# A change to a kernel

A Trainium2 kernel in raw Bass. Each change is traced through the code before it is run; then its result is given, and at the end why.

## The inputs

From the reference program:

~~~python
kernel_name = 'mk_adaln_d1_jaxref_r4_ee8f5a'
_drawn_inputs = setup_inputs
def setup_inputs(seed: int=0):
    np.random.seed(seed)
    _w = jnp.asarray
    def _L0_attn_setup():
        import jax, jax.numpy as jnp
        import numpy as np
        DIM = 256
        HEADS = 16
        HEAD_DIM = DIM // HEADS
        SCALE = float(HEAD_DIM ** (-0.25))
        ROPE_BASE = 10000.0
        def apply_rope(x):
            B, N, H, D = x.shape
            half = D // 2
            inv_freq = 1.0 / ROPE_BASE ** (jnp.arange(half, dtype=jnp.float32) / half)
            freqs = jnp.arange(N, dtype=jnp.float32)[:, None] * inv_freq[None, :]
            cos = jnp.cos(freqs)[None, :, None, :].astype(x.dtype)
            sin = jnp.sin(freqs)[None, :, None, :].astype(x.dtype)
            x1, x2 = (x[..., :half], x[..., half:])
            return jnp.concatenate([x1 * cos - x2 * sin, x1 * sin + x2 * cos], axis=-1)
        key = jax.random.key(seed)
        k1, k2, k3 = jax.random.split(key, 3)
        x = jax.random.normal(k1, (4, 1024, DIM), dtype=jnp.float32)
        w_qkv = jax.random.normal(k2, (DIM, 3 * DIM), dtype=jnp.float32) * 0.02
        w_out = jax.random.normal(k3, (DIM, DIM), dtype=jnp.float32) * 0.02
        return {'x': x, 'w_qkv': w_qkv, 'w_out': w_out}
    _L0_attn_in = _L0_attn_setup()
    def _L0_ffn_setup():
        import jax, jax.numpy as jnp
        import numpy as np
        B, S, D, H, E = (2, 512, 256, 1024, 8)
        key = jax.random.key(seed)
        k0, k1, k2, k3 = jax.random.split(key, 4)
        x = jax.random.normal(k0, (B, S, D), dtype=jnp.float32)
        router_w = jax.random.normal(k1, (E, D), dtype=jnp.float32) * 0.02
        w1 = jax.random.normal(k2, (E, D, H), dtype=jnp.float32) * 0.02
        w2 = jax.random.normal(k3, (E, H, D), dtype=jnp.float32) * 0.02
        return {'x': x, 'router_w': router_w, 'w1': w1, 'w2': w2}
    _L0_ffn_in = _L0_ffn_setup()
    _L0_c = _w((lambda *s: np.random.randn(*s).astype(np.float32) * 0.05)(8, 256))
    _L0_wmod = _w((lambda *s: np.random.randn(*s).astype(np.float32) * 0.05)(256, 6 * 256) * 256 ** (-0.5))
    _d = {'L0_attn_x': _L0_attn_in['x'], 'L0_attn_w_qkv': _L0_attn_in['w_qkv'], 'L0_attn_w_out': _L0_attn_in['w_out'], 'L0_ffn_router_w': _L0_ffn_in['router_w'], 'L0_ffn_w1': _L0_ffn_in['w1'], 'L0_ffn_w2': _L0_ffn_in['w2'], 'L0_c': _L0_c, 'L0_wmod': _L0_wmod}
    _x0 = _d['L0_attn_x']
    _d['L0_attn_x'] = jax.random.normal(jax.random.fold_in(jax.random.key(seed), 1), (8, 512, 256), dtype=_x0.dtype)
    del _x0
    return _d
def setup_inputs(seed=0):
    import zlib
    import numpy as np
    out = dict(_drawn_inputs(seed))
    spreads = {}
    factors = {'L0_attn_w_qkv': 8.0,
     'L0_attn_w_out': 8.0,
     'L0_ffn_router_w': 3.299,
     'L0_ffn_w1': 2.946,
     'L0_ffn_w2': 2.867,
     'L0_c': 2.839,
     'L0_wmod': 2.832}
    for name, (base, spread) in spreads.items():
        noise = np.random.default_rng([zlib.crc32(name.encode()), seed]).standard_normal(out[name].shape)
        drawn = base * np.exp(spread * noise) if base else spread * noise
        out[name] = jnp.asarray(drawn.astype(out[name].dtype))
    for name, factor in factors.items():
        out[name] = (out[name] * factor).astype(out[name].dtype)
    return out
~~~

## The kernel

This version passes the check below. Parts that the changes do not touch are left out, as marked.

~~~python
from contextlib import ExitStack
import numpy as np
import concourse.bass as bass
from concourse import mybir
ALU = mybir.AluOpType
ACT = mybir.ActivationFunctionType
AX_X = mybir.AxisListType.X
F32 = mybir.dt.float32
F16 = mybir.dt.float16
BF16 = mybir.dt.bfloat16
I32 = mybir.dt.int32
U32 = mybir.dt.uint32
P = 128
B, S, D = 8, 512, 256
NH, HD = 16, 16
E, H = 8, 1024
KT = D // P
MT = H // P
CPB = S // P
NC = B * CPB
T = B * S
VW = HD + 1
# ... lines 23 to 26 left out
CUT = PIECE // 2
MAXB = (2 * T + E * (P - 1)) // P
UC = 8
TB = -(-MAXB // UC) * UC
LN_EPS = 1e-5
MASKED = -1e30
DEN_MIN = 1e-6
# ... lines 34 to 108 stand in the diff
GB = 8
TG = 8
AHEAD = 5
SHARE_AHEAD = 1
SOON = 28
# ... lines 114 to 118 left out
        self.pairs = self.b * (unroll // 2) + self.c // 2
# ... lines 120 to 125 left out
def wait(eng, sem, value, most=None):
    if isinstance(value, int):
        if most is not None:
            value = min(value, most)
        if value <= 0:
            return
    eng.wait_ge(sem, value)
def adaln_block(nc, x, w_qkv, w_out, router_w, w1, w2, c_in, wmod, rope_cos, rope_sin, out):
    ctx = ExitStack()
    with ctx:
        def sb(name, shape, dt=F32):
            return ctx.enter_context(nc.sbuf_tensor(name, shape, dt))
        def sem(name):
            return ctx.enter_context(nc.semaphore(name))
        bank = [ctx.enter_context(nc.psum_tensor(f"bank{i}", [P, 512], F32)) for i in range(3)]
        hidden = [ctx.enter_context(nc.psum_tensor(f"hidden{g}", [P, 2, 512], F32)) for g in range(2)]
        bank += [hidden[g][:, i, :] for g in range(2) for i in range(2)]
        bank.append(ctx.enter_context(nc.psum_tensor("bank7", [P, 512], F32)))
# ... lines 144 to 147 left out
        w1s = [[[sb(f"w1{part}_k{k}_{g}", [P, E * CUT], F16) for g in range(2)] for k in range(KT)]
# ... lines 149 to 152 left out
        ident16 = sb("ident16", [P, P], F16)
        mask_row = sb("mask_row", [P, 2, P], BF16)
        later = sb("later", [P, 2, P // 2], BF16)
        upto = sb("upto", [P, P], F16)
        ones = sb("ones", [P, P], F16)
        minus_half = sb("minus_half", [P, 2])
# ... lines 159 to 164 stand in the diff
        am_flat = am[:, :, :, :].rearrange("p g o n -> p (g o n)")
        wo_b = am_flat[:, 0:4 * D]
        mod_t = sb("mod_t", [P, 2 * KT * B])
        mod_g, mod_gb = am_flat[:, 4 * D:6 * D], am_flat[:, 6 * D:8 * D]
        mod_b = sb("mod_b", [P, 4 * D])
        logits = sb("logits", [P, E, NC])
        xt = sb("xt", [P, 2 * CPB * D])
        st = sb("st", [P, 2, 6])
        mv = sb("mv", [P, 2, 2])
        var = sb("var", [P, 2])
# ... lines 175 to 181 stand in the diff
        v16 = sb("v16", [P, CPB, 2, NH, VW], F16)
        stacks = sb("stacks", [P, 2 * STACK + 3 * HD], F16)
        qst, kst = (stacks[:, q * STACK:(q + 1) * STACK].rearrange("p (h c d) -> p h c d", h=NH, c=4) for q in range(2))
        by_stack = stacks[:, 0:2 * STACK].rearrange("p (q h c) -> p q h c", q=2, c=4 * HD)
        highs, nothing = by_stack[:, :, :, 0:HD], by_stack[:, :, :, 3 * HD:4 * HD]
        lows = stacks[:, HD:2 * STACK + 3 * HD].rearrange("p (q n) -> p q n", q=2)[:, :, 0:STACK].rearrange(
# ... lines 188 to 192 left out
        state = sb("state", [P, 2, 2, NH * VW], F16)
        den = sb("den", [P, NH])
        attn = sb("attn", [P, D])
        aT = sb("aT", [P, D])
        x1 = sb("x1", [P, 2, D])
        h2 = sb("h2", [P, 2, D])
        h2T = sb("h2T", [P, D])
# ... lines 200 to 234 left out
            for part in parts:
                if g < part.shape[1] // (n * TG):
                    return part[:, g * n * TG:(g + 1) * n * TG].rearrange("p (n t) -> p n t", t=TG)
                g -= part.shape[1] // (n * TG)
        def late(t, lo, n, rows=P):
# ... lines 240 to 245 stand in the diff
        mod_s = (late(w2s[3], 0, 4 * D, B), late(w1s[1][0][0], 0, 2 * D, B))
        iota_i = late(w2s[3], 1152, P).bitcast(I32)
        tile_i = late(w2s[3], 1280, NC).bitcast(I32)
        rev_i = late(w2s[3], 1344, E * NC).bitcast(I32)
        cT = late(w2s[3], 1312, KT * B).rearrange("p (k b) -> p k b", k=KT)
        gate_s = late(w1s[1][0][0], 512, 2 * D, B).rearrange("p (q n) -> p q n", q=2)
# ... lines 252 to 259 left out
        chosen_flat = halves16[:, 768:1024]
        totals = flat[:, 1024:1152].bitcast(F16).rearrange("p (k n) -> p k n", k=2)
        odds = flat[:, 1280:1792].rearrange("p (k n) -> p k n", k=2)
        odds4 = odds.rearrange("p k (u n) -> p k u n", u=2)
        odd_sum = flat[:, 1792:2048].rearrange("p (k n) -> p k n", k=2)
# ... lines 265 to 271 stand in the diff
        s_modb = sem("s_modb")
        s_modg = sem("s_modg")
        s_gb = sem("s_gb")
        s_modgb = sem("s_modgb")
        s_w = [sem("s_w0"), sem("s_w1")]
# ... lines 277 to 282 stand in the diff
        s_act = sem("s_act")
        s_modr = sem("s_modr")
        s_ms = sem("s_ms")
        b_ = counters("b_", "block tile")
        c_ = counters("c_", "gi gs xh xl xT xTe hA hB lA lB sA sB gA gB glA glB y yl ys yw")
        s_g = [sem(f"s_g{q}") for q in range(GB)]
        s_h = [sem(f"s_h{q}") for q in range(GB)]
        s_shares = sem("s_shares")
        s_sc = sem("s_sc")
# ... lines 292 to 312 left out
        def steps_a(step, order, after={}, closing=None):
# ... lines 314 to 329 left out
        def piece(a, part, half):
            if a.c < KT:
                return w1s[part][a.c][half][:, bass.ds(a.b * CUT, CUT)].rearrange("p (m n) -> p m n", m=2)
            return w2s[2 * (a.c - KT) + half][:, bass.ds(a.b * 2 * CUT, 2 * CUT)].rearrange(
                "p (m q n) -> p m q n", m=2, q=2)[:, :, part, :]
        def staged(a, half):
            return stage[:, a.p, half * CUT:(half + 1) * CUT].rearrange("p (m n) -> p m n", m=2)
# ... lines 337 to 345 left out
        marks = {}
# ... lines 347 to 350 left out
        MOD_BANK = {1: 5, 2: 6}
        PE_C, PE_MOD_A, PE_MOD, PE_TOTAL, PE_RANK, PE_TABLE = 1, 2, 3, 4, 5, 6
        @block.vector
        def _(dve):
# ... lines 355 to 377 left out
            def mean_var(m, k, ready, done):
                wait(dve, a_[ready], m.n + 1)
                if m.n > CLOSING - k * NORM2:
                    wait(dve, a_["nb"], m.n + k * NORM2)
                v.bn_aggr(mv[:, k, :], st[:, k, :]).then_inc(a_[done], 1)
            def steadied(m):
                wait(dve, a_["mv"], m.n + 1, NC)
                wait(dve, a_["mv2"], m.n - NORM2 + 1)
                wait(dve, a_["rs"], m.n)
                v.tensor_scalar(var[:, :], mv[:, :, 1], LN_EPS, None, ALU.add).then_inc(a_["ve"], 1)
            def offset(m):
                wait(dve, a_["rs"], m.n + 1)
                wait(dve, a_["xn"], m.n, NC)
# ... lines 391 to 396 stand in the diff
                    wait(dve, a_["mv"], m.n)
                stats(x_slot(m), 0, "st")
            def first_modulation():
                dve.wait_ge(s_pe, PE_MOD_A)
# ... lines 401 to 421 stand in the diff
                    dve.wait_ge(s_ld["cos"], 16)
                    dve.wait_ge(s_ld["sin"], 16)
                wait(dve, a_["exp"], m.n)
# ... lines 425 to 430 stand in the diff
                v.tensor_tensor(rb[:, :].rearrange("p (h o d) -> p h o d", o=2, d=half_d), qk[:, :, ::-1, :],
                                sin_t[:, m.c:m.c + 1, :, :].broadcast_to([P, 2 * NH, 2, half_d]), ALU.mult)\
                    .then_inc(a_["rope"], 1)
            def features(m):
                wait(dve, a_["exp"], m.n + 1)
                v.scalar_tensor_tensor(out=feat[:, :], in0=feat[:, :], scalar=1.0, in1=rb[:, :],
                                       op0=ALU.min, op1=ALU.add).then_inc(a_["f"], 1)
            def scores_low(m, g):
                wait(dve, a_[f"sh{g}"], m.n + 1)
                v.scalar_tensor_tensor(out=amlo[:, g, :, :], in0=hidden[1][:, :, :], scalar=0.0,
                                       in1=amhi[:, g, :, :], op0=ALU.max, op1=ALU.subtract)\
                    .then_inc(a_[f"sl{g}"], 1)
            def state_low(m):
# ... lines 444 to 446 left out
                for u in range(2):
                    last = v.tensor_tensor(own(state[:, m.p, 1, :], u), own(bank[4][:, 0:NH * VW], u),
# ... lines 449 to 451 left out
            def denominator(m):
                wait(dve, a_["pv1"], m.n + 1)
                wait(dve, a_["at"], m.n)
                v.tensor_scalar(den[:, :], sums[:, :, HD], DEN_MIN, None, ALU.max).then_inc(a_["den"], 1)
            def reciprocal(m):
                wait(dve, a_["den"], m.n + 1)
                v.reciprocal(den[:, :], den[:, :]).then_inc(a_["rec"], 1)
            def quotient(m):
                wait(dve, a_["rec"], m.n + 1)
                wait(dve, a_["aT"], m.n)
                v.tensor_tensor(attn[:, :].rearrange("p (h d) -> p h d", d=HD), sums[:, :, 0:HD],
                                den[:, :].rearrange("p (h u) -> p h u", u=1).broadcast_to([P, NH, HD]),
                                ALU.mult).then_inc(a_["at"], 1)
            def residual(m):
                wait(dve, a_["pj"], m.n + 1)
                wait(dve, s_out[m.p], 16 * m.pairs)
                v.tensor_tensor(x1[:, m.p, :], bank[2][:, D:2 * D], x_slot(m), ALU.add).then_inc(a_["x1"], 1)
            def second_stats(m):
                wait(dve, a_["x1"], m.n + 1)
# ... lines 471 to 476 stand in the diff
                    last = v.scalar_tensor_tensor(out=piece(m, 1, half), in0=staged(m, half), scalar=WS,
                                                  in1=piece(m, 0, half), op0=ALU.mult, op1=ALU.subtract)
# ... lines 479 to 486 stand in the diff
            steps_a(steps_of(ORDER_DVE, works, OPENING_DVE), ORDER_DVE, {2: rest_of_modulation},
                    closing_of(CLOSING_DVE, works))
            ec = [E, NC]
            def over_e(t):
                return t.rearrange("p e i -> p i e")
# ... lines 492 to 497 left out
            lg = logits[:, :, :]
# ... lines 499 to 589 left out
            rows = index[:, :, 0]
# ... lines 591 to 604 left out
            def step_c(a):
# ... lines 606 to 627 left out
                if a.inside(MAXB):
                    for g, ready, done in ((0, "lA", "sA"), (1, "lB", "sB")):
                        wait(dve, c_[ready], a.n + 1)
                        dst = g32[:, a.p, g * 512:g * 512 + 512]
# ... lines 632 to 641 left out
        def _(pool):
# ... lines 643 to 703 left out
                g.tensor_tensor(rstd[:, :], var[:, :], minus_half[:, :], ALU.pow).then_inc(a_["rs"], 1)
# ... lines 705 to 716 left out
            def gated_weights(m):
                if m.back(-CPB + m.c).inside(NC):
# ... lines 719 to 721 left out
                    k, lo = m.c // KT, m.c % KT * P
                    into = ((m.b + 1) % 2)
                    g.tensor_tensor(wo_b[:, bass.ds(into * (KT * D) + k * D + lo, P)], wo[:, k, lo:lo + P],
                                    mod_g[:, bass.ds(into * D + lo, P)], ALU.mult).then_inc(a_["wb"], 1)
            def stack_k(m):
                wait(pool, a_["f"], m.n + 1)
                wait(pool, a_["Tk"], m.n)
                prev = m.back(1)
                if prev.inside(NC) and prev.c < CPB - 1:
                    wait(pool, a_["state"], (CPB - 1) * prev.b + prev.c + 1)
                f = feat[:, :].rearrange("p (q h u d) -> p q h u d", q=2, h=NH, u=1)
                g.tensor_copy(kst[:, :, 0:2, :], f[:, 1].broadcast_to([P, NH, 2, HD])).then_inc(a_["shk"], 1)
            def stack_low(m):
                wait(pool, a_["shq"], m.n + 1)
# ... lines 736 to 741 stand in the diff
            def gate_and_rows():
                first_gated_weights()
                row_constants()
            works = {
# ... lines 746 to 752 stand in the diff
                return r.rearrange("p (u i) -> p u i", u=1).broadcast_to([P, E, NC])
            pool.wait_ge(s_dve, marks["m1"])
            link(g.tensor_tensor(by_expert(odds[:, 0, :]), logits[:, :, :], each_e(small[:, 0, :]), ALU.subtract))
            marks["shifted"] = link.n
            pool.wait_ge(s_act, ACT_EXP2)
            pool.wait_ge(s_dve, marks["chosen"])
# ... lines 759 to 821 left out
        def _(act):
            v = nc.scalar
            def copy(out_, in_, scale=1.0):
                return v.activation(out_, in_, ACT.Copy, scale=scale)
# ... lines 826 to 832 left out
            def first_normalised(m):
                wait(act, a_["hT"], m.n)
                normalised(m, 0, h[:, :], x_slot(m), m.n + 1, "xn")
            def second_normalised(m):
                wait(act, a_["h2T"], m.n - 1)
                wait(act, s_row[m.p], 16 * m.pairs)
                normalised(m, 1, h2[:, m.p, :], x1[:, m.p, :], m.n + NORM2 + 1, "xn2")
            def earlier_done(m):
# ... lines 841 to 851 stand in the diff
                v.activation(rb[:, :], ra[:, :], ACT.Relu)
                v.activation(feat[:, :], ra[:, :], ACT.Exp).then_inc(a_["exp"], 1)
            def stack_q(m):
                wait(act, a_["f"], m.n + 1)
                wait(act, a_["Tq"], m.n)
                f = feat[:, :].rearrange("p (q h u d) -> p q h u d", q=2, h=NH, u=1)
                copy(qst[:, :, 0:3:2, :], f[:, 0].broadcast_to([P, NH, 2, HD])).then_inc(a_["shq"], 1)
            def q_copy(m):
                wait(act, a_["Tq"], m.n + 1)
                wait(act, a_["sc1"], m.n)
# ... lines 862 to 882 left out
            def h2_copy(m):
                wait(act, a_["h2T"], m.n + 1)
                wait(act, a_["lg"], m.n)
                copy(h2T[:, :], h2_bank(m)[:, 0:D]).then_inc(a_["h2Te"], 1)
            def logits_out(m):
                wait(act, a_["lg"], m.n + 1)
                copy(logits[:, :, bass.ds(m.n, 1)], lg_ps(m).rearrange("p (e u) -> p e u", u=1)).then_inc(a_["lge"], 1)
            def rows_of_modulation():
                act.wait_ge(s_pe, PE_MOD)
                rows = hidden[1][0:B, :, :].rearrange("p i n -> p (i n)").rearrange("p (q n) -> p q n", n=D)
                o = MOD["sb"] % (4 * D)
                copy(gates, rows[:, 0:4:3, :]).then_inc(s_modr, 1)
# ... lines 895 to 911 stand in the diff
                copy(dst, src[:, :].rearrange("p (n u) -> p n u", u=1).broadcast_to([P, n, TG])).then_inc(s_act, 1)
            act.wait_ge(s_pool, marks["shifted"])
            v.activation(odds[:, 0, :], odds[:, 0, :], ACT.Exp).then_inc(s_act, 1)
            act.wait_ge(s_pe, PE_TOTAL)
            copy(totals, bank[2][:, 0:2 * P].rearrange("p (k n) -> p k n", k=2)).then_inc(s_act, 1)
# ... lines 917 to 946 left out
        def _(pe):
            t = nc.tensor
            def mm3(dst, xhi_, xlo_, whi, wlo, start=True, stop=True):
                t.matmul(dst, xhi_, whi, start=start, stop=False)
                t.matmul(dst, xhi_, wlo, start=False, stop=False)
                return t.matmul(dst, xlo_, whi, start=False, stop=stop)
# ... lines 953 to 958 left out
            for k in range(KT):
                last = t.transpose(bank[0][:, k * B:(k + 1) * B], c_raw[:, k * P:(k + 1) * P], ident[0:B, 0:B])
            last.then_inc(s_pe, 1)
            def modulation_of(j):
                for k in range(KT):
                    last = t.matmul(bank[MOD_BANK[j]][0:B, :], cT[:, k, :], wmod_raw[k][j],
# ... lines 965 to 969 left out
            for q in range(2 * KT):
                for k in range(KT):
                    last = t.matmul(bank[1][:, q * B:(q + 1) * B], wmod_raw[k][0][:, q * P:(q + 1) * P], cT[:, k, :],
# ... lines 973 to 983 left out
            def bank_free(m, *users):
                for name, after in users:
                    u = m.back(-after)
                    if u.inside(NC):
                        wait(pe, a_[name], u.n + 1)
                        return
            def scores(m, g):
# ... lines 991 to 1006 left out
                for h_ in range(HG * g, HG * g + HG):
                    j, odd = h_ // 2, h_ % 2
                    rows = slice(64 * odd, 64 * odd + 64)
                    cols = slice(j * P, j * P + P)
                    o = (j % 4) * P
                    last = t.matmul(bank[5 + odd][:, o:o + P], kstT[rows, cols], qstT[rows, cols],
                                    start=False, stop=True, skip_group_check=True)
                last.then_inc(a_[f"sc{g}"], 1)
            def earlier(m):
# ... lines 1016 to 1020 left out
                for j in range(NH // 2):
                    two = slice(2 * j * VW, (2 * j + 2) * VW)
                    for i in range(2):
                        last = t.matmul(bank[7][:, two], qstT[:, j * P:(j + 1) * P], state[:, 1 - m.p, i, two],
                                        start=(j == i == 0), stop=False, skip_group_check=True)
                last.then_inc(a_["ear"], 1)
            def attend(m, g):
# ... lines 1028 to 1031 left out
                for h_ in range(HG * g, HG * g + HG):
                    o = bank[7][:, h_ * VW:(h_ + 1) * VW]
                    q = slice(h_ // 2 % 4 * P, (h_ // 2 % 4 + 1) * P)
                    hi, lo = amhi[:, g, h_ % 2, q], amlo[:, g, h_ % 2, q]
                    vhi, vlo = v16[:, m.c, 0, h_, :], v16[:, m.c, 1, h_, :]
                    t.matmul(o, hi, vhi, start=(m.c == 0), stop=False, skip_group_check=True)
                    t.matmul(o, hi, vlo, start=False, stop=False, skip_group_check=True)
                    last = t.matmul(o, lo, vhi, start=False, stop=True, skip_group_check=True)
                last.then_inc(a_[f"pv{g}"], 1)
            def transpose_parts(dst, src, n=2 * KT):
                for j in range(n):
                    last = t.transpose(dst[:, :].bitcast(F16)[:, j * P:(j + 1) * P], src[:, j * P:(j + 1) * P],
                                       ident16[:, :])
                return last
            def transpose_rows(dst, src):
                for k in range(KT):
                    c_k = slice(k * P, (k + 1) * P)
                    last = t.transpose(dst[:, c_k], src[:, c_k], ident[:, :])
                return last
            def flat4(t_):
                return t_.rearrange("p h c d -> p (h c d)")
            def product(dst, xT_, w, lo):
# ... lines 1054 to 1076 stand in the diff
                transpose_parts(bank[3], flat4(qst[:, :, :, :]), 8).then_inc(a_["Tq"], 1)
            def k_transpose(m):
                wait(pe, a_["slo"], m.n + 1)
                bank_free(m, ("qTs", -1), ("kTs", -1))
                transpose_parts(bank[3], flat4(kst[:, :, :, :]), 8).then_inc(a_["Tk"], 1)
            def state_product(m):
                if m.c == CPB - 1:
                    return
                wait(pe, a_["slo"], m.n + 1)
                wait(pe, a_["vlo"], m.n + 1)
                wait(pe, a_["stl"], (CPB - 1) * m.b + m.c)
                for j in range(NH // 2):
                    two = slice(2 * j, 2 * j + 2)
                    o = bank[4][:, two.start * VW:two.stop * VW]
                    for i in range(2):
                        last = t.matmul(o, flat4(kst[:, two, :, :]),
# ... lines 1093 to 1095 left out
            def a_transpose(m):
                wait(pe, a_["at"], m.n + 1)
                bank_free(m, ("hTe", 3), ("aTe", -1))
                transpose_rows(bank[0][:, D:2 * D], attn).then_inc(a_["aT"], 1)
            def projection(m):
                wait(pe, a_["aTe"], m.n + 1)
                if m.c == 0:
                    wait(pe, a_["wb"], m.n + CPB)
                bank_free(m, ("vlo", 3), ("x1", -1))
                lo = (m.b % 2) * (KT * D)
                product(bank[2][:, D:2 * D], aT[:, :], [wo_b[:, bass.ds(lo + k * D, D)] for k in range(KT)], slice(0, D))\
                    .then_inc(a_["pj"], 1)
# ... lines 1108 to 1114 stand in the diff
                else:
                    wait(pe, a_["lge"], m.n - 1)
# ... lines 1117 to 1123 stand in the diff
                last.then_inc(a_["lg"], 1)
            works = {
                "hT": h_transpose, "v": v_product, "qk": qk_product, "Tq": q_transpose, "Tk": k_transpose,
                "state": state_product, "sc0": lambda m: scores(m, 0), "sc1": lambda m: scores(m, 1),
                "ear": earlier, "pv0": lambda m: attend(m, 0), "pv1": lambda m: attend(m, 1),
                "aT": a_transpose, "pj": projection, "h2T": h2_transpose, "lg": router,
# ... lines 1130 to 1132 left out
            pe.wait_ge(s_dve, marks["chosen"])
            for half in range(2):
                last = t.matmul(bank[2][:, half * P:(half + 1) * P], chosen_flat[:, half * P:(half + 1) * P], ones[:, :],
# ... lines 1136 to 1140 left out
            for half in range(2):
                e_ = slice(half * E // 2, (half + 1) * E // 2)
                last = t.matmul(local[:, e_, :], totals[:, half, :], chunks_before[:, :, :], start=False, stop=True,
                                skip_group_check=True)
            last.then_inc(s_pe, 1)
            for t_ in range(2 * NC):
# ... lines 1147 to 1149 left out
                last = t.matmul(bank[7][:, 0:TB], group_of(places_in, g_, P)[:, :, u], group_of(blocks_in, g_, TB)[:, :, u],
# ... lines 1151 to 1163 left out
            def step_c(a):
# ... lines 1165 to 1169 left out
                if a.inside(MAXB):
                    e = expert[a.n]
                    wait(pe, c_["xTe"], a.n + 1)
                    for mt in range(MT):
# ... lines 1174 to 1176 left out
                        dst = hidden[g][:, q // 2, q % 2 * 2 * P:(q % 2 + 1) * 2 * P]
                        for k in range(KT):
# ... lines 1179 to 1182 left out
                            last = t.matmul(dst[:, P:2 * P], w1s[1][k][g][:, w_], both[:, 0, :],
# ... lines 1184 to 1189 left out
                if m.inside(MAXB):
# ... lines 1191 to 1193 left out
                    for mt in range(MT):
# ... lines 1195 to 1200 left out
                        last = t.matmul(y[:, D:2 * D], glo[:, m.p, c_m], w2s[mt // 2][:, bass.ds(w_, D)],
# ... lines 1202 to 1206 left out
        def _(sp):
# ... lines 1208 to 1227 left out
            def load_piece(a):
                wait(sp, a_["wlo"], a.n - 1)
                if a.c < KT:
                    src = w1_v[:, bass.ds(a.b, 1), a.c, :].rearrange("p e h -> p (e h)")
                    dst = stage[:, a.p, :]
                else:
# ... lines 1234 to 1236 left out
                    dst = stage[:, a.p, :].rearrange("p (m d) -> p m d", m=q)
                sp.dma_start(dst, src).then_inc(s_w[a.p], 16)
            def load_wmod(j, done):
                for k in range(KT):
                    sp.dma_start(wmod_raw[k][j], wmod[k * P:(k + 1) * P, 512 * j:512 * j + 512]).then_inc(done, 16)
            load_x(At(0, 0, CPB))
# ... lines 1243 to 1249 stand in the diff
            sp.dma_start(sin_t[:, :, :, :], rope_sin).then_inc(s_ld["sin"], 16)
            sp.dma_start(rw_raw, router_w).then_inc(s_ld["rw"], 16)
            load_wmod(1, s_ld["wmod"])
            load_wmod(2, s_ld["wmod"])
            load_x(At(0, 2, CPB))
# ... lines 1255 to 1257 left out
            def rest_of_modulation():
                sp.wait_ge(s_dve, marks["mod"])
# ... lines 1260 to 1290 left out
def rope_tables():
# ... lines 1292 to 1294 left out
    scale = np.float32(Q_SCALE / WS)
# ... lines 1296 to 1311 left out
~~~

## The check

Each version is built for the chip and then run in the instruction-level simulator with its race detector on. The run must end, and the outputs must be finite and agree with the reference within bounds. A version can fail by a data race, a semaphore race, a deadlock, NaN or inf, wrong values, a read of memory that it has not written, or a refusal by the build. The simulator fills memory that was never written with NaN and refuses most reads of bytes that still belong to an earlier tile. The race detector takes semaphore waits and drains, with what follows from them, as order. Queue order serves between TensorE's matmuls and transposes, except in the row-tile case below; on another engine it does not order a compute instruction's write after an earlier compute instruction's read, whatever the distance. It also counts as data races, when nothing orders them, two engines on one PSUM bank and 32-partition quadrant, reads included; two matmuls from different row tiles of one tiling mode into one bank and quadrant; and two Pool instructions in which different Q7 cores both read or both write the same 16 partitions, the cores being counted from each operand's start partition. A wait on an engine's compute instruction covers its earlier compute instructions. Most reads of SBUF or PSUM bytes last written under another tensor's name are refused, padding included.

## Change 1, to the kernel above

~~~diff
--- before.py
+++ after.py
@@ -34,75 +34,33 @@
 TOP_EPS = 1e-9
 GATE_MIN = 0.25
 WS = 64.0
-Q_SCALE = WS * float(HD ** -0.25)
-ORDER_PE = (("aT", 4), ("ear", 3), ("sc1", 3), ("pj", 4), ("hT", 0), ("h2T", 6), ("Tk", 2), ("pv0", 3), ("v", 0),
-    ("Tq", 2), ("pv1", 3), ("lg", 6), ("state", 2), ("sc0", 2), ("qk", 0))
-ORDER_DVE = (("st2", 5), ("st", 0), ("mv2", 5), ("mv", 0), ("ve", 0), ("f", 2), ("sl0", 3), ("nb", 0), ("rope", 1),
-    ("stl", 3), ("x1", 4), ("hTe", 0), ("sl1", 3), ("wlo", 1), ("vlo", 0), ("den", 3), ("rec", 3), ("at", 3))
-ORDER_POOL = (("rs", 0), ("shk", 2), ("slo", 2), ("wb", 4), ("R", 1), ("xm2", 5), ("h2", 5))
-ORDER_ACT = (("exp", 2), ("sh0", 3), ("shq", 2), ("sth", 3), ("aTe", 4), ("xn", 0), ("sh1", 3), ("whi", 1),
-    ("kTs", 2), ("xn2", 5), ("vhi", 0), ("h2Te", 6), ("qTs", 2), ("lge", 6))
-ORDER_SP = (("ldx", 0), ("modg", 6), ("modb", 7), ("so", 6), ("ro", 6), ("ld", 0), ("modgb", 6), ("gb", 6))
+Q_SCALE = float(HD ** -0.25)
+ORDER_PE = (("aT", 4), ("ear", 3), ("sc1", 3), ("pj", 4), ("hT", 0), ("h2T", 7), ("Tk", 2), ("pv0", 3), ("v", 0),
+    ("Tq", 2), ("pv1", 3), ("lg", 7), ("state", 2), ("sc0", 2), ("qk", 0))
+ORDER_DVE = (("st2", 6), ("st", 0), ("mv2", 6), ("mv", 0), ("ve", 0), ("f", 2), ("sl0", 3), ("nb", 0), ("rope", 1),
+    ("stl", 3), ("x1", 4), ("sl1", 3), ("wlo", 1), ("vlo", 0), ("den", 3), ("rec", 3), ("at", 3))
+ORDER_POOL = (("rs", 0), ("whi", 1), ("hl", 0), ("shk", 2), ("slo", 2), ("wb", 4), ("R", 1), ("xm2", 6), ("h2", 6))
+ORDER_ACT = (("exp", 2), ("sh0", 3), ("shq", 2), ("sth", 3), ("aTe", 4), ("xn", 0), ("hTe", 0), ("hh", 0),
+    ("sh1", 3), ("kTs", 2), ("xn2", 6), ("vhi", 0), ("h2Te", 7), ("qTs", 2), ("lge", 7))
+ORDER_SP = (("ldx", 0), ("modg", 7), ("modb", 8), ("so", 6), ("ro", 7), ("ld", 0), ("modgb", 7), ("gb", 7))
 OPENING_PE = {0: (("hT", 0), ("qk", 0), ("v", 0)),
     1: (("hT", 0), ("mod1", 0), ("v", 0), ("qk", 0))}
-OPENING_DVE = {0: (("st", 0), ("mv", 0), ("ve", 0), ("nb", 0), ("hTe", 0)),
-    1: (("st", 0), ("mv", 0), ("ve", 0), ("nb", 0), ("rope", 1), ("vlo", 1), ("hTe", 0), ("wlo", 1), ("vlo", 0))}
-OPENING_ACT = {0: (("xn", 0),),
-    1: (("xn", 0), ("vhi", 1), ("whi", 1), ("vhi", 0))}
-CLOSING = 28
-CLOSING_PE = (("aT", 24), ("ear", 25), ("sc1", 25), ("pv0", 25), ("Tk", 26), ("state", 26), ("pj", 24), ("Tq", 26),
-    ("hT", 28), ("h2T", 22), ("pv1", 25), ("sc0", 26), ("lg", 22), ("v", 28), ("qk", 28), ("aT", 25), ("sc1", 26),
-    ("ear", 26), ("pj", 25), ("state", 27), ("Tk", 27), ("hT", 29), ("h2T", 23), ("pv0", 26), ("Tq", 27), ("lg", 23),
-    ("v", 29), ("pv1", 26), ("sc0", 27), ("qk", 29), ("aT", 26), ("ear", 27), ("sc1", 27), ("Tk", 28), ("state", 28),
-    ("hT", 30), ("pj", 26), ("h2T", 24), ("Tq", 28), ("pv0", 27), ("lg", 24), ("pv1", 27), ("sc0", 28), ("v", 30),
-    ("qk", 30), ("sc1", 28), ("aT", 27), ("Tk", 29), ("h2T", 25), ("ear", 28), ("state", 29), ("pv0", 28),
-    ("Tq", 29), ("hT", 31), ("lg", 25), ("pj", 27), ("sc0", 29), ("pv1", 28), ("qk", 31), ("Tk", 30), ("sc1", 29),
-    ("aT", 28), ("v", 31), ("ear", 29), ("pv0", 29), ("pj", 28), ("Tq", 30), ("pv1", 29), ("state", 30), ("sc0", 30),
-    ("aT", 29), ("ear", 30), ("h2T", 26), ("pj", 29), ("sc1", 30), ("Tk", 31), ("lg", 26), ("pv0", 30), ("Tq", 31),
-    ("pv1", 30), ("sc0", 31), ("state", 31), ("aT", 30), ("ear", 31), ("h2T", 27), ("sc1", 31), ("lg", 27),
-    ("pv0", 31), ("pj", 30), ("pv1", 31), ("h2T", 28), ("aT", 31), ("lg", 28), ("pj", 31), ("h2T", 29), ("lg", 29),
-    ("h2T", 30), ("lg", 30), ("h2T", 31), ("lg", 31))
-CLOSING_DVE = (("f", 26), ("st2", 23), ("sl0", 25), ("st", 28), ("mv", 28), ("stl", 25), ("mv2", 23), ("st", 29),
-    ("ve", 28), ("rope", 27), ("nb", 28), ("sl1", 25), ("x1", 24), ("mv", 29), ("hTe", 28), ("st2", 24), ("mv2", 24),
-    ("den", 25), ("st", 30), ("rec", 25), ("ve", 29), ("at", 25), ("nb", 29), ("f", 27), ("sl0", 26), ("vlo", 28),
-    ("rope", 28), ("stl", 26), ("sl1", 26), ("x1", 25), ("mv", 30), ("st2", 25), ("hTe", 29), ("mv2", 25),
-    ("wlo", 27), ("ve", 30), ("f", 28), ("den", 26), ("rec", 26), ("vlo", 29), ("at", 26), ("stl", 27), ("nb", 30),
-    ("sl0", 27), ("rope", 29), ("hTe", 30), ("x1", 26), ("sl1", 27), ("f", 29), ("st", 31), ("st2", 26), ("mv", 31),
-    ("den", 27), ("rec", 27), ("mv2", 26), ("ve", 31), ("stl", 28), ("at", 27), ("sl0", 28), ("nb", 31),
-    ("rope", 30), ("vlo", 30), ("sl1", 28), ("wlo", 28), ("f", 30), ("hTe", 31), ("x1", 27), ("den", 28),
-    ("st2", 27), ("rec", 28), ("sl0", 29), ("at", 28), ("rope", 31), ("mv2", 27), ("stl", 29), ("vlo", 31),
-    ("ve", 32), ("sl1", 29), ("x1", 28), ("f", 31), ("den", 29), ("st2", 28), ("nb", 32), ("rec", 29), ("at", 29),
-    ("mv2", 28), ("sl0", 30), ("stl", 30), ("wlo", 29), ("sl1", 30), ("ve", 33), ("nb", 33), ("den", 30), ("x1", 29),
-    ("st2", 29), ("rec", 30), ("mv2", 29), ("ve", 34), ("at", 30), ("sl0", 31), ("stl", 31), ("nb", 34), ("sl1", 31),
-    ("x1", 30), ("st2", 30), ("mv2", 30), ("den", 31), ("ve", 35), ("rec", 31), ("at", 31), ("nb", 35), ("wlo", 30),
-    ("x1", 31), ("st2", 31), ("mv2", 31), ("ve", 36), ("nb", 36), ("wlo", 31))
-CLOSING_POOL = (("shk", 26), ("slo", 26), ("rs", 28), ("R", 27), ("xm2", 23), ("h2", 23), ("rs", 29), ("shk", 27),
-    ("slo", 27), ("R", 28), ("wb", 24), ("xm2", 24), ("wb", 25), ("rs", 30), ("shk", 28), ("slo", 28), ("h2", 24),
-    ("R", 29), ("xm2", 25), ("shk", 29), ("rs", 31), ("slo", 29), ("h2", 25), ("R", 30), ("shk", 30), ("wb", 26),
-    ("slo", 30), ("xm2", 26), ("R", 31), ("wb", 27), ("rs", 32), ("wb", 28), ("shk", 31), ("h2", 26), ("slo", 31),
-    ("xm2", 27), ("wb", 29), ("h2", 27), ("rs", 33), ("rs", 34), ("xm2", 28), ("h2", 28), ("wb", 30), ("xm2", 29),
-    ("h2", 29), ("rs", 35), ("xm2", 30), ("h2", 30), ("rs", 36), ("xm2", 31), ("h2", 31), ("wb", 31))
-CLOSING_ACT = (("exp", 26), ("sh0", 25), ("shq", 26), ("whi", 27), ("sth", 25), ("aTe", 24), ("sh1", 25),
-    ("kTs", 26), ("xn", 28), ("xn2", 23), ("qTs", 26), ("h2Te", 22), ("exp", 27), ("lge", 22), ("sh0", 26),
-    ("shq", 27), ("vhi", 28), ("sth", 26), ("xn", 29), ("aTe", 25), ("sh1", 26), ("xn2", 24), ("kTs", 27),
-    ("h2Te", 23), ("exp", 28), ("qTs", 27), ("vhi", 29), ("sth", 27), ("lge", 23), ("shq", 28), ("sh0", 27),
-    ("xn2", 25), ("whi", 28), ("aTe", 26), ("xn", 30), ("sh1", 27), ("kTs", 28), ("exp", 29), ("h2Te", 24),
-    ("qTs", 28), ("sth", 28), ("shq", 29), ("lge", 24), ("sh0", 28), ("whi", 29), ("vhi", 30), ("xn", 31),
-    ("xn2", 26), ("sh1", 28), ("kTs", 29), ("h2Te", 25), ("aTe", 27), ("exp", 30), ("qTs", 29), ("lge", 25),
-    ("shq", 30), ("sth", 29), ("sh0", 29), ("sh1", 29), ("aTe", 28), ("vhi", 31), ("kTs", 30), ("exp", 31),
-    ("qTs", 30), ("shq", 31), ("sh0", 30), ("aTe", 29), ("sth", 30), ("h2Te", 26), ("xn2", 27), ("sh1", 30),
-    ("kTs", 31), ("qTs", 31), ("xn2", 28), ("sh0", 31), ("lge", 26), ("sth", 31), ("aTe", 30), ("h2Te", 27),
-    ("sh1", 31), ("lge", 27), ("xn2", 29), ("whi", 30), ("h2Te", 28), ("aTe", 31), ("xn2", 30), ("lge", 28),
-    ("h2Te", 29), ("whi", 31), ("xn2", 31), ("lge", 29), ("h2Te", 30), ("lge", 30), ("h2Te", 31), ("lge", 31))
-CLOSING_SP = (("so", 22), ("ldx", 28), ("ldx", 29), ("so", 23), ("ro", 22), ("ldx", 30), ("ld", 28), ("ro", 23),
-    ("so", 24), ("ldx", 31), ("ld", 29), ("modb", 24), ("ro", 24), ("so", 25), ("ld", 30), ("so", 26), ("gb", 22),
-    ("gb", 23), ("modgb", 24), ("gb", 24), ("ro", 25), ("ro", 26), ("so", 27), ("gb", 25), ("gb", 26), ("ro", 27),
-    ("gb", 27), ("ld", 31), ("so", 28), ("ro", 28), ("gb", 28), ("so", 29), ("ro", 29), ("so", 30), ("ro", 30),
-    ("so", 31), ("gb", 29), ("ro", 31), ("gb", 30), ("gb", 31))
-NORM2 = 5
+OPENING_DVE = {0: (("st", 0), ("mv", 0), ("ve", 0), ("nb", 0)),
+    1: (("st", 0), ("mv", 0), ("ve", 0), ("nb", 0), ("rope", 1), ("vlo", 1), ("wlo", 1), ("vlo", 0), ("wql", 1)),
+    2: (("st2", 6), ("st", 0), ("mv2", 6), ("mv", 0), ("ve", 0), ("f", 2), ("sl0", 3), ("nb", 0), ("rope", 1), ("stl", 3), ("x1", 4), ("sl1", 3), ("wlo", 1), ("vlo", 0), ("den", 3), ("rec", 3), ("at", 3), ("wql", 1))}
+OPENING_ACT = {0: (("xn", 0), ("hTe", 0), ("hh", 0), ("wqh", 0)),
+    1: (("xn", 0), ("hTe", 0), ("hh", 0), ("vhi", 1), ("vhi", 0), ("rows", 0))}
+CLOSING = 48
+CLOSING_PE = ()
+CLOSING_DVE = ()
+CLOSING_POOL = ()
+CLOSING_ACT = ()
+CLOSING_SP = ()
+NORM2 = 6
 BOTH_NORMS = ("ve", "rs", "nb")
 LAG_C = 2
 NOWHERE = 2 * T
+PLAIN = 3
 OUT = -3e38
 ROUND = 1.5 * 2 ** 23
 HALF_DOWN = 0.5 - 0.5 / P
@@ -159,6 +117,7 @@
         cos_t = sb("cos_t", [P, CPB, HD // 2])
         sin_t = sb("sin_t", [P, CPB, 2, HD // 2])
         wq = sb("wq", [P, KT, 3 * D])
+        wq16 = wq[:, :, :].bitcast(F16).rearrange("p k n -> p (k n)").rearrange("p (k c n) -> p k c n", k=KT, c=2)
         wo = sb("wo", [P, KT, D])
         rw32 = sb("rw32", [P, KT, E])
         am = sb("am", [P, 2, 2, 4 * P])
@@ -175,7 +134,8 @@
         rstd = sb("rstd", [P, 2])
         nb = sb("nb", [P, 2])
         h = sb("h", [P, D])
-        hT = sb("hT", [P, 2, D])
+        hT = sb("hT", [P, D])
+        h16 = sb("h16", [P, 2, D], F16)
         ra = sb("ra", [P, 2 * D])
         rb = sb("rb", [P, 2 * D])
         feat = sb("feat", [P, 2 * D])
@@ -240,6 +200,7 @@
             half = t.shape[1] // 2
             return t[:, half:2 * half].bitcast(F32)[0:rows, lo:lo + n]
         wmod_raw = [[late(w2s[(k * 3 + j) // 4], (k * 3 + j) % 4 * 512, 512) for j in range(3)] for k in range(KT)]
+        wq_raw = [late(w1s[0][0][k], 0, 3 * D) for k in range(KT)]
         rw_raw = late(w2s[2], 1280, D, E)
         c_raw = late(w2s[2], 1536, D, B)
         c_exp = late(w2s[2], 1792, KT * B).rearrange("p (k b) -> p k b", k=KT)
@@ -265,7 +226,7 @@
         fits = mod_b[:, 0:E * TB].rearrange("p (e j) -> p e j", e=E)
         def counters(prefix, names):
             return {k: sem(prefix + k) for k in names.split()}
-        a_ = counters("a_", "st mv ve rs nb xn hT hTe v vhi vlo qk rope R exp f shq shk slo Tq qTs Tk kTs"
+        a_ = counters("a_", "st mv ve rs nb xn hT hTe hh hl v vhi vlo qk rope R exp f shq shk slo Tq qTs Tk kTs"
                             " state sth stl ear sc0 sh0 sl0 sc1 sh1 sl1 pv0 pv1 den rec at aT aTe pj"
                             " wb x1 st2 mv2 xn2 xm2 h2 h2T h2Te lg lge whi wlo")
         s_x = [sem(f"s_x{c}") for c in range(CPB)]
@@ -277,6 +238,8 @@
         s_out = [sem("s_out0"), sem("s_out1")]
         s_row = [sem("s_row0"), sem("s_row1")]
         s_ld = {k: sem("s_ld_" + k) for k in ("c", "wmod0", "wmod", "wq", "wo", "rw", "cos", "sin")}
+        s_wqh = sem("s_wqh")
+        s_wql = sem("s_wql")
         s_pool = sem("s_pool")
         s_dve = sem("s_dve")
         s_pe = sem("s_pe")
@@ -391,6 +354,8 @@
                 wait(dve, a_["xn2"], m.n - NORM2)
                 v.scalar_tensor_tensor(out=nb[:, :], in0=mv[:, :, 0], scalar=-1.0, in1=rstd[:, :],
                                        op0=ALU.mult, op1=ALU.mult).then_inc(a_["nb"], 1)
+                if m.n == 0:
+                    first_modulation()
             def first_stats(m):
                 wait(dve, s_x[m.c], 16 * (m.b + 1))
                 if m.n > CLOSING:
@@ -401,21 +366,12 @@
                 for q, add in enumerate((0.0, 1.0)):
                     n_ = slice(q * KT * B, (q + 1) * KT * B)
                     link(v.tensor_scalar(mod_t[:, n_], bank[1][:, n_], add, None, ALU.add))
-            def h_modulated(m):
-                wait(dve, a_["hT"], m.n + 1)
-                wait(dve, a_["qk"], m.n - 1)
-                wait(dve, a_["v"], m.n - 1)
-                if isinstance(m.n, int) and m.n == 0:
-                    first_modulation()
-                for k in range(KT):
-                    last = v.tensor_scalar(hT[:, m.p, k * P:(k + 1) * P], bank[0][:, k * P:(k + 1) * P],
-                                           mod_t[:, bass.ds((KT + k) * B + m.b, 1)], mod_t[:, bass.ds(k * B + m.b, 1)],
-                                           ALU.mult, ALU.add)
-                last.then_inc(a_["hTe"], 1)
+                marks["mod_t"] = link.n
             def v_low(m):
                 wait(dve, a_["vhi"], m.n + 1)
-                v.tensor_tensor(v16[:, m.c, 1, :, 0:HD], bank[2][:, 0:D].rearrange("p (h d) -> p h d", d=HD),
-                                v16[:, m.c, 0, :, 0:HD], ALU.subtract).then_inc(a_["vlo"], 1)
+                v.scalar_tensor_tensor(out=v16[:, m.c, 1, :, 0:HD], in0=bank[2][:, 0:D].rearrange("p (h d) -> p h d", d=HD),
+                                       scalar=1.0 if m.n < PLAIN else 1.0 / WS, in1=v16[:, m.c, 0, :, 0:HD],
+                                       op0=ALU.mult, op1=ALU.subtract).then_inc(a_["vlo"], 1)
             def rope(m):
                 wait(dve, a_["qk"], m.n + 1)
                 if isinstance(m.n, int) and m.n == 0:
@@ -425,6 +381,18 @@
                 wait(dve, a_["f"], m.n)
                 half_d = HD // 2
                 qk = bank[1][:, :].rearrange("p (h o d) -> p h o d", o=2, d=half_d)
+                if m.n < PLAIN:
+                    v.scalar_tensor_tensor(out=ra[:, :].rearrange("p (h d) -> p h d", d=half_d),
+                                           in0=bank[1][:, :].rearrange("p (h d) -> p h d", d=half_d), scalar=WS,
+                                           in1=cos_t[:, m.c:m.c + 1, :].broadcast_to([P, 4 * NH, half_d]),
+                                           op0=ALU.mult, op1=ALU.mult)
+                    for o in range(2):
+                        last = v.scalar_tensor_tensor(
+                            out=rb[:, :].rearrange("p (h o d) -> p h o d", o=2, d=half_d)[:, :, o, :],
+                            in0=qk[:, :, 1 - o, :], scalar=WS,
+                            in1=sin_t[:, m.c, o:o + 1, :].broadcast_to([P, 2 * NH, half_d]), op0=ALU.mult, op1=ALU.mult)
+                    last.then_inc(a_["rope"], 1)
+                    return
                 v.tensor_tensor(ra[:, :].rearrange("p (h d) -> p h d", d=half_d),
                                 bank[1][:, :].rearrange("p (h d) -> p h d", d=half_d),
                                 cos_t[:, m.c:m.c + 1, :].broadcast_to([P, 4 * NH, half_d]), ALU.mult)
@@ -471,6 +439,11 @@
                 if m.n > CLOSING - NORM2:
                     wait(dve, a_["mv2"], m.n)
                 stats(x1[:, m.p, :], 1, "st2")
+            def qkv_low(m):
+                k = m.n
+                dve.wait_ge(s_wqh, k + 1)
+                v.scalar_tensor_tensor(out=wq16[:, k, 1, :], in0=wq_raw[k], scalar=WS, in1=wq16[:, k, 0, :],
+                                       op0=ALU.mult, op1=ALU.subtract).then_inc(s_wql, 1)
             def weights_low(m):
                 wait(dve, a_["whi"], m.n + 1)
                 for half in range(2):
@@ -479,8 +452,8 @@
                 last.then_inc(a_["wlo"], 1)
             works = {
                 "st": first_stats, "mv": lambda m: mean_var(m, 0, "st", "mv"),
-                "ve": steadied, "nb": offset, "hTe": h_modulated, "vlo": v_low,
-                "rope": rope, "f": features, "sl0": lambda m: scores_low(m, 0), "sl1": lambda m: scores_low(m, 1),
+                "ve": steadied, "nb": offset, "vlo": v_low,
+                "rope": rope, "wql": qkv_low, "f": features, "sl0": lambda m: scores_low(m, 0), "sl1": lambda m: scores_low(m, 1),
                 "stl": state_low, "den": denominator, "rec": reciprocal, "at": quotient, "x1": residual,
                 "st2": second_stats, "mv2": lambda m: mean_var(m, 1, "st2", "mv2"),
                 "wlo": weights_low}
@@ -736,6 +709,15 @@
                 wait(pool, a_["shk"], m.n + 1)
                 g.tensor_tensor(lows, feat[:, :].rearrange("p (q h d) -> p q h d", q=2, h=NH), highs, ALU.subtract)\
                     .then_inc(a_["slo"], 1)
+            def h_low16(m):
+                if m.n < PLAIN:
+                    return
+                wait(pool, a_["hh"], m.n - PLAIN + 1)
+                g.tensor_tensor(h16[:, 1, :], hT[:, :], h16[:, 0, :], ALU.subtract).then_inc(a_["hl"], 1)
+            def weights_high(m):
+                wait(pool, s_w[m.p], 16 * (m.pairs + 1))
+                g.tensor_scalar(piece(m, 0, 0), staged(m, 0), WS, None, ALU.mult)
+                g.tensor_scalar(piece(m, 0, 1), staged(m, 1), WS, None, ALU.mult).then_inc(a_["whi"], 1)
             def rotated(m):
                 wait(pool, a_["rope"], m.n + 1)
                 g.tensor_tensor(ra[:, :], ra[:, :], rb[:, :], ALU.add).then_inc(a_["R"], 1)
@@ -746,7 +728,7 @@
                 "rs": root,
                 "xm2": lambda m: modulated(m, 1, ALU.mult, "xn2", "xm2"),
                 "h2": lambda m: modulated(m, 0, ALU.add, "xm2", "h2"),
-                "shk": stack_k, "slo": stack_low, "R": rotated, "wb": gated_weights}
+                "shk": stack_k, "slo": stack_low, "R": rotated, "whi": weights_high, "hl": h_low16, "wb": gated_weights}
             steps_a(steps_of(ORDER_POOL, works), ORDER_POOL, {0: mask_constants, 1: sum_constants, 2: place_constants, 3: gate_and_rows, 4: chunk_constants},
                     closing_of(CLOSING_POOL, works))
             def each_e(r):
@@ -841,11 +823,32 @@
                 prev = m.back(1)
                 if prev.inside(NC) and prev.c > 0:
                     wait(act, a_["ear"], (CPB - 1) * prev.b + prev.c)
+            def h_modulated(m):
+                wait(act, a_["hT"], m.n + 1)
+                if m.n > PLAIN:
+                    wait(act, a_["hl"], m.n - PLAIN)
+                else:
+                    wait(act, a_["qk"], m.n)
+                    wait(act, a_["v"], m.n)
+                if m.n == 0:
+                    act.wait_ge(s_dve, marks["mod_t"])
+                for k in range(KT):
+                    last = v.activation(hT[:, k * P:(k + 1) * P], bank[0][:, k * P:(k + 1) * P], ACT.Identity,
+                                        bias=mod_t[:, bass.ds(k * B + m.b, 1)],
+                                        scale=mod_t[:, bass.ds((KT + k) * B + m.b, 1)])
+                last.then_inc(a_["hTe"], 1)
+            def h_high(m):
+                if m.n < PLAIN:
+                    return
+                wait(act, a_["hTe"], m.n + 1)
+                wait(act, a_["qk"], m.n)
+                wait(act, a_["v"], m.n)
+                copy(h16[:, 0, :], hT[:, :]).then_inc(a_["hh"], 1)
             def v_high(m):
                 wait(act, a_["v"], m.n + 1)
                 wait(act, a_["pv1"], m.n - CPB + 1)
-                copy(v16[:, m.c, 0, :, 0:HD], bank[2][:, 0:D].rearrange("p (h d) -> p h d", d=HD))\
-                    .then_inc(a_["vhi"], 1)
+                copy(v16[:, m.c, 0, :, 0:HD], bank[2][:, 0:D].rearrange("p (h d) -> p h d", d=HD),
+                     1.0 if m.n < PLAIN else 1.0 / WS).then_inc(a_["vhi"], 1)
             def relu_exp(m):
                 wait(act, a_["R"], m.n + 1)
                 wait(act, a_["slo"], m.n)
@@ -895,17 +898,15 @@
                 copy(mod_s[0][:, o:o + D], rows[:, 1, :]).then_inc(s_modr, 1)
                 v.activation(mod_s[1][:, 0:D], rows[:, 2, :], ACT.Copy, bias=1.0).then_inc(s_modr, 1)
                 copy(rw32[:, :, :], bank[7][:, 0:KT * E].rearrange("p (k e) -> p k e", k=KT)).then_inc(s_modr, 1)
-            def weights_high(m):
-                wait(act, s_w[m.p], 16 * (m.pairs + 1))
-                copy(piece(m, 0, 0), staged(m, 0), WS)
-                copy(piece(m, 0, 1), staged(m, 1), WS).then_inc(a_["whi"], 1)
-                if isinstance(m.n, int) and m.n == 1:
-                    rows_of_modulation()
+            def qkv_high(m):
+                act.wait_ge(s_ld["wq"], 16 * KT)
+                for k in range(KT):
+                    copy(wq16[:, k, 0, :], wq_raw[k], WS).then_inc(s_wqh, 1)
             works = {
-                "xn": first_normalised, "vhi": v_high, "exp": relu_exp, "shq": stack_q,
+                "rows": lambda m: rows_of_modulation(), "xn": first_normalised, "wqh": qkv_high, "hh": h_high, "hTe": h_modulated, "vhi": v_high, "exp": relu_exp, "shq": stack_q,
                 "qTs": q_copy, "kTs": k_copy, "sh0": lambda m: scores_high(m, 0), "sh1": lambda m: scores_high(m, 1),
                 "sth": state_high, "aTe": attention_copy, "xn2": second_normalised, "h2Te": h2_copy,
-                "lge": logits_out, "whi": weights_high}
+                "lge": logits_out}
             steps_a(steps_of(ORDER_ACT, works, OPENING_ACT), ORDER_ACT, {},
                     closing_of(CLOSING_ACT, works))
             for dst, src, n in ((places_by_tile, places, P), (blocks_by_tile, blocks, TB)):
@@ -1054,23 +1055,34 @@
                 for k in range(KT):
                     last = t.matmul(dst, xT_[:, k * P:(k + 1) * P], w[k][:, lo], start=(k == 0), stop=(k == KT - 1))
                 return last
-            w_qkv_k = [wq[:, k, :] for k in range(KT)]
+            def product16(dst, m, lo):
+                for k in range(KT):
+                    hi_, lo_ = (h16[:, c, k * P:(k + 1) * P] for c in range(2))
+                    last = mm3(dst, hi_, lo_, wq16[:, k, 0, lo], wq16[:, k, 1, lo], start=(k == 0), stop=(k == KT - 1))
+                return last
+            def qkv(dst, m, lo):
+                if m.n < PLAIN:
+                    return product(dst, hT, wq_raw, lo)
+                pe.wait_ge(s_wql, KT)
+                return product16(dst, m, lo)
             def h_transpose(m):
                 wait(pe, a_["xn"], m.n + 1)
                 bank_free(m, ("aTe", -4), ("hTe", -1))
                 transpose_rows(bank[0][:, 0:D], h).then_inc(a_["hT"], 1)
             def v_product(m):
                 wait(pe, a_["hTe"], m.n + 1)
+                wait(pe, a_["hl"], m.n - PLAIN + 1)
                 if isinstance(m.n, int) and m.n == 0:
                     pe.wait_ge(s_ld["wq"], 16 * KT)
                 bank_free(m, ("x1", -4), ("vlo", -1))
-                product(bank[2][:, 0:D], hT[:, m.p, :], w_qkv_k, slice(2 * D, 3 * D)).then_inc(a_["v"], 1)
+                qkv(bank[2][:, 0:D], m, slice(2 * D, 3 * D)).then_inc(a_["v"], 1)
             def qk_product(m):
                 wait(pe, a_["hTe"], m.n + 1)
+                wait(pe, a_["hl"], m.n - PLAIN + 1)
                 if isinstance(m.n, int) and m.n == 0:
                     pe.wait_ge(s_ld["wq"], 16 * KT)
-                bank_free(m, ("lge", -6), ("h2Te", -6), ("rope", -1))
-                product(bank[1][:, :], hT[:, m.p, :], w_qkv_k, slice(0, 2 * D)).then_inc(a_["qk"], 1)
+                bank_free(m, ("lge", -7), ("h2Te", -7), ("rope", -1))
+                qkv(bank[1][:, :], m, slice(0, 2 * D)).then_inc(a_["qk"], 1)
             def q_transpose(m):
                 wait(pe, a_["slo"], m.n + 1)
                 bank_free(m, ("kTs", 0), ("qTs", -1))
@@ -1108,7 +1120,7 @@
             def h2_transpose(m):
                 wait(pe, a_["h2"], m.n + 1)
                 if m.n < NC - 3:
-                    bank_free(m, ("rope", 5), ("lge", -1), ("h2Te", -1))
+                    bank_free(m, ("rope", 6), ("lge", -1), ("h2Te", -1))
                 elif m.n == NC - 3:
                     wait(pe, a_["qTs"], NC)
                     wait(pe, a_["kTs"], NC)
@@ -1117,7 +1129,7 @@
                 transpose_rows(h2_bank(m)[:, 0:D], h2[:, m.p, :]).then_inc(a_["h2T"], 1)
             def router(m):
                 wait(pe, a_["h2Te"], m.n + 1)
-                bank_free(m, ("h2Te", 0), ("rope", 5), ("lge", -1))
+                bank_free(m, ("h2Te", 0), ("rope", 6), ("lge", -1))
                 for k in range(KT):
                     last = t.matmul(lg_ps(m), h2T[:, k * P:(k + 1) * P], rw32[:, k, :], start=(k == 0),
                                     stop=(k == KT - 1), skip_group_check=True)
@@ -1243,7 +1255,7 @@
             sp.dma_start(c_raw, c_in).then_inc(s_ld["c"], 16)
             load_wmod(0, s_ld["wmod0"])
             for k in range(KT):
-                sp.dma_start(wq[:, k, :], w_qkv[k * P:(k + 1) * P, :]).then_inc(s_ld["wq"], 16)
+                sp.dma_start(wq_raw[k], w_qkv[k * P:(k + 1) * P, :]).then_inc(s_ld["wq"], 16)
             load_x(At(0, 1, CPB))
             sp.dma_start(wo[:, :, :], w_out.rearrange("(k p) n -> p k n", p=P)).then_inc(s_ld["wo"], 16)
             sp.dma_start(cos_t[:, :, :], rope_cos).then_inc(s_ld["cos"], 16)
~~~

### Trace

1. The diff, hunk by hunk.
- Constants: `Q_SCALE` loses `WS`. The norm-2 works move one step later (`st2`, `mv2`, `xn2`, `xm2`, `h2` at 6; `h2T`, `h2Te`, `lg`, `lge`, `ro` at 7). `x1` stays at 4, `so` at 6. `hTe` moves to ACT, `whi` to Pool; `hh`, `hl`, `wqh`, `wql`, `rows` are new. CLOSING lists are emptied, CLOSING is 48, NORM2 6, PLAIN 3.
- Buffers: `wq16` is an fp16 view of `wq`; `hT` is single, `h16` new; `wq_raw` lies in the upper halves of `w1s[0][0][k]`.
- Semaphores: `a_hh`, `a_hl`, `s_wqh`, `s_wql`.
- DVE: `first_modulation` runs after `nb(0)`; `h_modulated` leaves; `v_low` and `rope` get scales; `qkv_low` is new.
- Pool: `h_low16`, `weights_high`. ACT: `h_modulated`, `h_high`, `qkv_high`, scaled `v_high`.
- PE: `qkv` picks an fp32 or a split fp16 product; bank 1 offsets go from 6 and 5 to 7 and 6. SP loads w_qkv into `wq_raw`.

2. Scale. `scale = np.float32(Q_SCALE / WS)` now holds HD^-0.25/64. For m >= 3 the weights carry 64, so q and k come out right; v is multiplied by `1.0 / WS` in both `vhi` and `vlo`. For m < 3 `rope` multiplies by WS, and v uses 1.0. The shapes in the plain branch are [P,64,8] and [P,32,8] per `o`, with `qk[:, :, 1 - o, :]` matching the earlier reversed index. Values agree on the printed lines.

3. Are bytes of `wq_raw` overwritten while still needed? PIECE is 1024 (one row of H), so a `w1s` tensor has 4096 fp16 columns and its upper half holds 1024 fp32; 768 fit. Column 2048 is first written at b=4, m=16, by `weights_high`. Its Pool queue has passed `rs(17)`, which follows `ve(17)`, long after the `wql` and plain products. `wq16` is written by `wqh` and `wql` before `pe.wait_ge(s_wql, KT)`. This use is ordered.

4. `hT` and `h16`. m=1, 2, 3: `h_modulated` waits for `qk` and `v` >= m, so PE has read the previous `hT`. m=4: `hl` >= 1 means `hl(3)` has read `hT` and `h16[:, 0]`, and it itself waited `hh(3)`. `hh(m)` waits `qk`, `v` >= m before overwriting `h16`; `hl(m)` follows `hh(m)`. Counts: `hh` increments from m=3, so `m.n - PLAIN + 1` is 1 at m=3. Ordered and consistent.

5. Does the new `hl` create a cycle? At step m Pool runs `rs(m)`, `whi(m-1)`, `hl(m)`, `shk(m-2)`. `hl(m)` needs ACT through `hh(m)`; ACT before it has `exp(m-2)`, which needs `R(m-2)` (Pool step m-1) and `slo(m-3)`. Nothing there needs `shk(m-2)`. `rows` waits PE_MOD in step 1; the body of `mod1` and of the hooks is left out, so that wait cannot be closed here.

6. The removed DVE wait on `hT` in `h_modulated`: does `mv(1)` still come after `nb(0)` has read `mv`? `mean_var` waits `st` >= 2; that increment is by `st(1)`, issued after `nb(0)` on DVE, and a wait on an engine's compute instruction covers its earlier compute instructions. It also holds at m=20 and for `mv2`, behind `st2`.

7. Operands: ACT.Identity takes [P,1] scale and bias, which the Trainium skill's ScalarE page allows. Pool's new operands (`hT`, `h16`, `stage`, `w1s`, `w2s`) are all SBUF. `scalar_tensor_tensor` takes one PSUM input. `mm3` with fp16 sets start only at k=0. Legal. `m.n < PLAIN` assumes a plain integer; the step helper is left out, and `m.n < NC - 3` is already used the same way.

8. Bank 1: `h2T(m)` at step m+7 waits `rope(m+6)`, which DVE runs at step m+7 after `qk(m+6)` of step m+6. `qk(m+7)` comes later in that PE step and looks back 7 to `lge(m)`. The offsets follow the shift.

9. `x1` has two slots, `x1 = sb("x1", [P, 2, D])`. Readers of slot m.p: `st2(m)`, `xn2(m)` through `x1[:, m.p, :]`, and presumably the store `so(m)`. The next writer is `x1(m+2)`, at DVE step m+6. In the old order `xn2(m)` ran at ACT step m+5, ahead of `aTe(m+2)` at step m+6; `x1(m+2)` waits `pj(m+2)`, which waits `aTe(m+2)`, so the read was covered. In the new order `xn2(m)` is also at step m+6. ACT there runs ..., `("aTe", 4)`, `("xn", 0)`, `hTe`, `hh`, `sh1`, `kTs`, `("xn2", 6)`. So `aTe(m+2)` now precedes `xn2(m)` and its semaphore says nothing about it.

10. Does another wait cover it? Take m=0 at step 6.
- DVE: `st2(0)`, `st(6)`, `mv2(0)`, `mv(6)`, `ve(6)`, `f(4)`, `sl0(3)`, `nb(6)`, `rope(5)`, `stl(3)`, `x1(2)`. `nb(6)` waits `xn2` >= 6 - 6 = 0: no wait. `xn2(0)` waits `nb` >= 7, so it can start only after `nb(6)`, when `x1(2)` is just two works away.
- `x1(2)` waits `pj` >= 3 and `s_out[0]` >= 16. `pj(2)` waits `aTe` >= 3 and `vlo(5)`, from step 5. `sh0(3)`, behind `sl0(3)`, precedes `xn2(0)` on ACT.
- PE before `pj(2)`: `aT(2)`, `ear(3)`, `sc1(3)`, needing ACT work up to step 5 or `exp`, `sh0` of step 6, all ahead of `xn2(0)`.
None covers it.

11. What remains is `s_out[0]`, raised by `so(0)`; the body of `so` is left out. `residual`'s use of `s_out` against `s_row` for `h2` suggests a store of x1 that needs `x1(0)` only; such a store orders the DMA's read, not the ACT read. The same pair recurs at m=1 and `x1(3)`, m=12 and `x1(14)`, and last at m=29 and `x1(31)`.

12. `st2(m)` before `x1(m+2)` on DVE: `mv2(m)` waits `st2(m)`, so that read is safe. `h2` slots: `xn2(m)` waits `s_row` and `h2T` >= m-1, which cover `ro(m-2)` and `h2T(m-2)`.

13. Weighing. The fp16 split, the scales and the new buffers trace clean. The weak place is `x1`: moving `xn2` to shift 6 while `x1` remains at 4 with two slots leaves DVE's write of `x1(m+2)` unordered against ACT's read in `xn2(m)`, unless the unseen `so` waits for `xn2`. The forecast is a data race, first on `x1` slot 0 between `xn2(0)` and `x1(2)`. Lesser possibilities are a deadlock at `rows` and a pass if `so` covers the read.

Verdict before the run: it fails with a data race (chance of passing: 33 in 100).

### Result

The version failed with a data race.

~~~text
RaceCondition: Single-core race (core 0)
READ(x1) without proper synchronization with prior op WRITE(x1) which is DVE instruction #103, but this READ is only synchronized with DVE instructions through #100.
Prior Instruction I-274 : DVE TensorTensor wait:S[s_out0]>=16 out=[dt.float32@x1_set:[[512, 128], [1, 256]]] in=[dt.float32@bank2_set+256:[[512, 128], [1, 256]], dt.float32@xt_set+512:[[2048, 128], [1, 256]]] op=AluOpType.add  update:S[a_x1]++1
Current Instruction I-5654 : ACT Activation wait:S[a_nb]>=7 out=[dt.float32@h2_set:[[512, 128], [1, 256]]] in=[dt.float32@x1_set:[[512, 128], [1, 256]], dt.float32@nb_set+1:[[2, 128], [1, 1]], dt.float32@rstd_set+1:[[2, 128], [1, 1]], 0] func=ActivationFunctionType.Identity  update:S[a_xn2]++1
~~~

## Trying a fix

Steps 9 to 11 found this fault. `a_nb>=7` marks the reader as `xn2(0)`; `s_out0>=16` marks DVE #103 as `x1(2)`. ACT is ordered only through DVE #100. `residual` must wait for `xn2(m-2)`, a count of m-1.

~~~diff
--- before.py
+++ after.py
@@ -434,4 +434,5 @@
                 wait(dve, a_["pj"], m.n + 1)
                 wait(dve, s_out[m.p], 16 * m.pairs)
+                wait(dve, a_["xn2"], m.n - 1)
                 v.tensor_tensor(x1[:, m.p, :], bank[2][:, D:2 * D], x_slot(m), ALU.add).then_inc(a_["x1"], 1)
             def second_stats(m):
~~~

The wait orders ACT's read of an `x1` slot before DVE's next write there. The new risk is a cycle: `x1(m+2)` now needs `xn2(m)` of the same step. That work needs `nb(m+6)`, and the ACT works ahead of it need `f(m+4)`, `sl0(m+3)` and `rope(m+5)`, all earlier on DVE, so no cycle is seen. Unprinted waits, or a second fault behind the first, such as wrong values, remain possible. Chance of passing: 72 in 100.

The patched version passed the check.

The run confirms the wait in `residual`: no race is reported, the build and outputs pass, and the feared cycle does not occur; the patched version was not run on a chip. The patch cures the fault and keeps the whole change. It gives up the overlap of `x1(m+2)`, and of the DVE works queued behind it, with `xn2(m)`. The forecast's `sl0(m+3)` rests likely on left-out lines of `scores`. The printed code shows no second place to mend.

## Why change 1 failed

The rule that decides the case is that a write to a slot must be ordered, directly or through other waits, after the earlier reads of that slot.

The kernel before the change had several guards, among them these two. `wait(dve, a_["xn2"], m.n - NORM2)`, with `NORM2` at 5, held `nb(6)` until `xn2(0)` was done, and `nb(6)` precedes `x1(2)` on DVE. The other was the ACT order: `xn2(0)` came before `aTe(2)`, for which `x1(2)` waits through `pj(2)`.

A chip is exposed to the same race: the Trainium skill's overview page calls engines independent and unsynchronised access to the same memory a real hazard.

The trace in hindsight. The forecast was right. Steps 9 and 10 decided it and hold, with the wait `6 - 6 = 0`. Step 9 credits only the `aTe` path with the old cover; the old `nb` wait, 6 - 5 = 1, was a second one. Step 11 left the body of `so` open; the result settles that `s_out[0]` >= 16 does not order the ACT read. Step 5 rested on left-out lines for `rows`; the patched version passed, so `rows` is no deadlock there. Step 3 inferred `PIECE`, whose line is left out.

To carry over. When a software-pipelined reader is moved to a later step, recompute for each slotted buffer it reads whether the next writer of that slot is still ordered after it, directly or through other waits, including waits whose offset (here `NORM2`) moves with the shift.
